# A change to a kernel

A Trainium2 kernel in raw Bass. Each change is traced through the code before it is run; then its result is given, and at the end why.

## The inputs

From the reference program:

~~~python
kernel_name = 'mk_hybrid_d1_jaxref_r4_1f7057'
~~~

The reference program's inputs, by name, type and shape:

~~~text
L0_attn_a_x: float32 [16, 512, 256]
L0_attn_a_Wq: float32 [256, 256]
L0_attn_a_bq: float32 [256]
L0_attn_a_Wk: float32 [256, 256]
L0_attn_a_bk: float32 [256]
L0_attn_a_Wv: float32 [256, 256]
L0_attn_a_bv: float32 [256]
L0_attn_a_Wo: float32 [256, 256]
L0_attn_a_bo: float32 [256]
L0_attn_b_Wqkv: float32 [256, 768]
L0_attn_b_Wo: float32 [256, 256]
L0_ffn_g_info: float32 [12, 2, 256]
L0_ffn_W_qkv: float32 [256, 768]
L0_ffn_W_proj: float32 [256, 256]
L0_ffn_b_proj: float32 [256]
~~~

## The kernel

This version passes the check below. Parts that the changes do not touch are left out, as marked.

~~~python
from contextlib import ExitStack
import concourse.bass as bass
from concourse import mybir
F32 = mybir.dt.float32
BF16 = mybir.dt.bfloat16
ALU = mybir.AluOpType
ACT = mybir.ActivationFunctionType
AX = mybir.AxisListType
P = 128
NB = 16
L = 512
D = 256
H = 16
DH = D // H
T = L // P
KT = D // P
G = 4
NG = H // G
REG = 5
XW = 32
EPS = 1e-5
PARTS = 6 * DH
MASK = PARTS
SHIFT = PARTS + 2
ROWS = PARTS + 4
VW = 32
AHEAD = 6
BIG = float(2.0 ** 100)
CAUSAL, SPLIT, ROTARY = "causal", "split", "rotary"
STAGES = [CAUSAL, SPLIT, ROTARY, SPLIT]
Q_BLOCKS = [0, 0, 0, 1, 1, 2]
K_BLOCKS = [0, 1, 2, 0, 1, 0]
TURNS = {
    1: ([("xt", 1, 0)], [("xt", 1, 1)]),
    2: ([("sh", 0, 1)], [("og", -1, 3)]),
    3: ([("xo", -1, 3)], [("ex", 0, 0)]),
    4: ([("qk", 1, 0)], [("qk", 1, 1)]),
    5: ([("qk", 1, 2)], [("qk", 1, 3)]),
    6: ([("sh", 0, 2)], [("og", 0, 0)]),
    7: ([("xo", 0, 0)], [("ex", 0, 1)]),
    8: ([("v", 1, 0)], [("v", 1, 1)]),
    9: ([("ot", -1, 0)], [("ot", -1, 1)]),
    10: ([("sh", 0, 3)], [("og", 0, 1)]),
    11: ([("xo", 0, 1)], [("ex", 0, 2)]),
    12: ([("out", -1, 0)], []),
    13: ([("out", -1, 1)], []),
    14: ([("sh", 1, 0)], [("og", 0, 2)]),
    15: ([("xo", 0, 2)], [("ex", 0, 3)]),
}
PREPARE = [("xt", 0), ("xt", 1), ("qk", 0), ("qk", 1), ("qk", 2), ("qk", 3), ("v", 0), ("v", 1)]
def finish_turns(kind):
    return ([("og", 3)] + ([("xo", 3)] if kind == SPLIT else [])
            + [("ot", 0), ("ot", 1), ("out", 0), ("out", 1)])
def chunks_of(slot):
    g, c, pair = slot // G, slot % G // 2, slot % 2
    return [(G * g + 2 * pair + i, c) for i in range(2)]
def values_of(slot):
    n = slot - 2
    return (0, n // T, n % T) if n >= 0 else (-1, NG - 1, T + n)
def turns_of(kind, b, slot, place=None):
    first, second = TURNS.get(slot, ([], []))
    turns = first + second if place is None else (first, second)[place]
    return [t for t in turns if b + t[1] < NB and (t[0] not in ("ex", "xo") or kind == SPLIT)]
def max_head(b, slot):
    h = slot + AHEAD
    off, h = (0, h) if h < H else (1, h - H)
    return (off, h) if b + off < NB else None
def key_start(kind, kt):
    return kt * P if kind == CAUSAL else 0
def chunk_offset(kind, kt):
    return (L - key_start(kind, kt - 1)) if kt % 2 else 0
class Batch:
    def __init__(self, s, n, turn=None):
        self.s, self.n, self.turn = s, n, turn
    def __add__(self, k):
        return Batch(self.s, self.n + k, self.turn)
    def index(self):
        return self.n if self.turn is None else self.turn * 2 + self.n
    def one(self):
        return bass.ds(self.index(), 1)
LOOPS = (NB - 2) // 2
def over_batches(eng, body):
    body(0)
    with eng.Fori(1, NB, 1) as b:
        body(b)
def wait_before(eng, sem, b, base, still=None):
    if not isinstance(b, int) or b + base:
        wait_reg(eng, sem, b + base, still)
def wait_reg(eng, sem, value, still=None):
    eng.wait_ge(sem, value)
    if still is not None and not isinstance(value, int):
        eng.sem_inc(still, 1)
class Count:
    def __init__(self, sem, labels, step=1):
        self.sem, self.step = sem, step
        self.at = {lab: (i + 1) * step for i, lab in enumerate(labels)}
        assert len(self.at) == len(labels)
    def after(self, B, *label):
        lab = lambda n: (B.s, n) + label
        if B.turn is None:
            return self.at[lab(B.n)]
        second = self.at[lab(B.n + 2)]
        d = self.at[lab(B.n + 4)] - second
        c = second - d
        assert c > 0 and all(self.at.get(lab(B.n + 2 * i), c) == c + d * i for i in range(LOOPS))
        return B.turn * d + c
    def wait(self, eng, B, *label, still=None):
        if B.turn is None and B.n < 0:
            return
        wait_reg(eng, self.sem, self.after(B, *label), still)
    def wait_earlier(self, eng, B, back, *label):
        v = self.after(B, *label) - self.step * back
        if B.turn is None and v <= 0:
            return
        eng.wait_ge(self.sem, v)
    def position(self, B, *label):
        return self.at[(B.s, B.n) + label] // self.step - 1
def steps_of(per_body, first=None, last=None):
    out = []
    for s, kind in enumerate(STAGES):
        if first:
            out += [(s, 0) + lab for lab in first(kind)]
        for b in range(NB):
            out += [(s, b + off) + lab for off, lab in per_body(kind, b)]
        if last:
            out += [(s, NB - 1) + lab for lab in last(kind)]
    return out
def hybrid_blocks(nc, x_in, w, consts, out):
    ctx = ExitStack()
    with ctx:
        def sb(name, shape, dt=F32):
            return ctx.enter_context(nc.sbuf_tensor(name, shape, dt))
        def ps(name, shape):
            return ctx.enter_context(nc.psum_tensor(name, shape, F32))
        def sem(name):
            return ctx.enter_context(nc.semaphore(name))
        xs = [x_in] + [nc.dram_tensor(f"x_after_{s}", (NB, L, D), F32, kind="Internal").ap() for s in range(3)] + [out]
        q_stack_d = nc.dram_tensor("q_stack_d", (NB, SHIFT, H, L), BF16, kind="Internal").ap()
        k_stack_d = nc.dram_tensor("k_stack_d", (NB, SHIFT, H, L), BF16, kind="Internal").ap()
        mask_d = nc.dram_tensor("mask_d", (4, NB * L), BF16, kind="Internal").ap()
# ... lines 141 to 171 left out
        q_stack = [sb(f"q_stack{i}", [P, H, L], BF16) for i in range(2)]
# ... lines 173 to 177 left out
        shift_rows = sb("shift_rows", [2 * G * T, P], BF16)
# ... lines 179 to 212 left out
        def turn_steps(kind, b):
            return [(off, (k, i)) for slot in range(H) for k, off, i in turns_of(kind, b, slot)]
        turn_args = (turn_steps, lambda kind: PREPARE + [("sh", 0)], finish_turns)
        turn_full = Count(sem("turn_full"), steps_of(*turn_args))
        turn_free = Count(sem("turn_free"), steps_of(*turn_args))
        def max_steps(kind, b):
            res = []
            for slot in range(H):
                m = max_head(b, slot)
                if m:
                    res += [(m[0], (m[1], t)) for t in range(T)]
                if kind == SPLIT and slot % G == 1:
                    res.append((0, ("extra", slot // G)))
            return res
        max_args = (max_steps, lambda kind: [(h, t) for h in range(AHEAD) for t in range(T)])
        sm_full = Count(sem("scores_full"), steps_of(*max_args))
        max_done = Count(sem("max_done"), steps_of(*max_args))
        chunks = (lambda kind, b: [(0, lab) for slot in range(H) for lab in chunks_of(slot)],)
        groups = (lambda kind, b: [(0, (g,)) for g in range(NG)],)
        tiles = (lambda kind, b: [(0, (g, kt)) for g in range(NG) for kt in range(T)],)
        st_full = Count(sem("scores_t_full"), steps_of(*chunks))
        exp_done = Count(sem("exp_done"), steps_of(*chunks))
        pv_done = Count(sem("pv_done"), steps_of(*tiles))
        o_taken = Count(sem("o_taken"), steps_of(*groups))
        o_inv = Count(sem("o_inv"), steps_of(*groups))
        o_scaled = Count(sem("o_scaled"), steps_of(*groups))
        def per_group_shift(kind, b):
            return [(off, (i,)) for slot in range(H) for k, off, i in turns_of(kind, b, slot) if k == "sh"]
        shift_args = (per_group_shift, lambda kind: [(0,)])
        shift_high = Count(sem("shift_high"), steps_of(*shift_args))
        shift_ready = Count(sem("shift_ready"), steps_of(*shift_args))
        shift_in = Count(sem("shift_in"), steps_of(*shift_args), 16)
        nexts = (lambda kind, b: [(1, ())] if b + 1 < NB else [], lambda kind: [()])
        x_loaded = Count(sem("x_loaded"), steps_of(*nexts), 16)
        bn_done = Count(sem("bn_done"), steps_of(*nexts))
        stats_done = Count(sem("stats_done"), steps_of(*nexts))
        eps_done = Count(sem("eps_done"), steps_of(*nexts))
        rstd_done = Count(sem("rstd_done"), steps_of(*nexts))
        xn_done = Count(sem("xn_done"), steps_of(*nexts))
        qx_done = Count(sem("qx_done"), steps_of(*nexts))
        q_in = Count(sem("q_in"), steps_of(*nexts), 16)
        k_in = Count(sem("k_in"), steps_of(*nexts), 16)
        def of_next(items):
            return (lambda kind, b: [(1, i) for i in items] if b + 1 < NB else [], lambda kind: list(items))
        split_steps = Count(sem("split_steps"), steps_of(*of_next([(j, i) for j in range(4) for i in range(4)])))
        rot_steps = Count(sem("rot_steps"), steps_of(*of_next([(j, i) for j in range(4) for i in range(3)])))
        parts_out = Count(sem("parts_out"), steps_of(*of_next([(j, i) for j in range(4) for i in range(6)])), 16)
        prevs = (lambda kind, b: [(-1, ())] if b else [], None, lambda kind: [()])
        res_loaded = Count(sem("res_loaded"), steps_of(*prevs), 16)
        res_biased = Count(sem("res_biased"), steps_of(*prevs))
        res_halves = (lambda kind, b: [(-1, (v,)) for v in range(2)] if b else [], None, lambda kind: [(0,), (1,)])
        res_done = Count(sem("res_done"), steps_of(*res_halves))
        stored = Count(sem("stored"), steps_of(lambda kind, b: [(-1, ())], None, lambda kind: [()]), 16)
        xmax_exp = Count(sem("extra_exp"), steps_of(lambda kind, b: [(0, (g,)) for g in range(NG)] if kind == SPLIT else []))
        extra_steps = Count(sem("extra_steps"), steps_of(
            lambda kind, b: [(0, (g, i)) for g in range(NG) for i in range(4)] if kind == SPLIT else []))
        consts_in = sem("consts_in")
        preset = sem("preset")
        masks_cleared = sem("masks_cleared")
        rotary_in = sem("rotary_in")
        c_x = sem("c_x"); c_bn = sem("c_bn"); c_stats = sem("c_stats"); c_eps = sem("c_eps")
        c_rstd = sem("c_rstd"); c_xn = sem("c_xn"); c_tr = sem("c_tr"); c_trc = sem("c_trc")
        c_q = sem("c_q"); c_prod = sem("c_prod"); c_sq = sem("c_sq"); c_dots = sem("c_dots")
        c_norm = sem("c_norm"); c_inv = sem("c_inv"); c_cos = sem("c_cos"); c_simb = sem("c_simb")
        c_sim = sem("c_sim"); c_ext = sem("c_ext"); c_all = sem("c_all"); c_step = sem("c_step")
        c_rows = sem("c_rows"); c_rt = sem("c_rt"); c_rtc = sem("c_rtc"); c_dram = sem("c_dram")
        c_masks = sem("c_masks"); g_step = sem("g_step")
        still = sem("passed")
        block = ctx.enter_context(nc.Block())
        def run_stage(eng, s, first, body, finish):
            first(Batch(s, 0))
            body(Batch(s, 0))
            with eng.Fori(0, LOOPS, 1) as i:
                body(Batch(s, 1, i))
                body(Batch(s, 2, i))
            body(Batch(s, NB - 1))
            finish(Batch(s, NB - 1))
        def stage_start(eng, s):
            if s:
                eng.wait_ge(stored.sem, 16 * (NB + 1) * s)
            else:
                eng.wait_ge(consts_in, 16 * len(loads))
                eng.wait_ge(preset, PRESETS)
        nothing = lambda B: None
        loads = []
        weights = {k: [(tile[k][:, :, :], w[f"{name}_{k}"].rearrange("(k p) n -> p k n", p=P))
# ... lines 299 to 310 left out
        PRESETS = 5 * 2 + 1 + 2
        QX_ROWS = PARTS
        @block.sync
        def _(sp):
            for dst, src in loads:
                sp.dma_start(dst, src).then_inc(consts_in, 16)
            stage_start(sp, 0)
            def load_x(B):
                xn_done.wait(sp, B + (-1), still=still)
                sp.dma_start(x_new[:, :, :],
                             xs[B.s][B.one()].rearrange("a (t p) d -> p (a t) d", p=P)).then_inc(x_loaded.sem, 16)
            def load_stack(B, q):
                kind = STAGES[B.s]
                tile, dram, blocks, here = ((q_stack, q_stack_d, Q_BLOCKS, q_in) if q
                                            else (k_stack, k_stack_d, K_BLOCKS, k_in))
                for j in ((0, 1) if q else (2, 3)):
                    split_steps.wait(sp, B, j, 3, still=still)
                    for i, part in enumerate(blocks):
                        row = DH * i + 8 * (j % 2)
                        sp.dma_start(dram[B.one(), row:row + 8].rearrange("a r h t -> (a r h) t"),
                                     parts[:, j, part, :]).then_inc(parts_out.sem, 16)
                parts_out.wait(sp, B, 1 if q else 3, 5, still=still)
                if B.n >= 2 or B.turn is not None:
                    st_full.wait(sp, B + (-2), H - 1, 1, still=still)
                    if q:
                        qx_done.wait(sp, B + (-2), still=still)
                rows = SHIFT if kind == SPLIT else PARTS
                sp.dma_start(tile[B.n % 2][0:rows, :, :],
                             dram[B.one(), 0:rows].rearrange("a r h t -> (a r) h t")).then_inc(here.sem, 16)
            def shift_dma(B, g):
                turn_free.wait(sp, B, "sh", g, still=still)
                sp.dma_start(q_stack[B.n % 2][SHIFT:SHIFT + 2, G * g:G * g + G, :],
                             shift_rows[:, :]).then_inc(shift_in.sem, 16)
            def load_residual(B):
                stored.wait(sp, B + (-1), still=still)
                sp.dma_start(x_res[:, :, :],
                             xs[B.s][B.one()].rearrange("a (t p) d -> p (a t) d", p=P)).then_inc(res_loaded.sem, 16)
            def store(B):
                res_done.wait(sp, B, 1, still=still)
                sp.dma_start(xs[B.s + 1][B.one()].rearrange("a (t p) d -> p (a t) d", p=P),
                             x_res[:, :, :]).then_inc(stored.sem, 16)
            def first(B):
                load_x(B)
                load_stack(B, True)
                load_stack(B, False)
                shift_dma(B, 0)
            def body(B):
                nxt = B.n + 1 < NB
                if nxt:
                    load_x(B + 1)
                if B.n:
                    load_residual(B + (-1))
                else:
                    sp.sem_inc(stored.sem, 16)
                shift_dma(B, 1)
                if nxt:
                    load_stack(B + 1, True)
                shift_dma(B, 2)
                if nxt:
                    load_stack(B + 1, False)
                shift_dma(B, 3)
                if B.n:
                    store(B + (-1))
                if nxt:
                    shift_dma(B + 1, 0)
            def finish(B):
                load_residual(B)
                store(B)
            n_class = 0
            for s, kind in enumerate(STAGES):
                if s:
                    stage_start(sp, s)
                if s == 1:
                    for dst, src in weights[ROTARY]:
                        sp.dma_start(dst, src).then_inc(rotary_in, 16)
                if kind == SPLIT:
                    base = NB * n_class
                    def class_batch(b, base=base):
                        wait_before(sp, c_xn, b, base, still)
                        sp.dma_start(x_new[:, :, :],
                                     xs[s][bass.ds(b, 1)].rearrange("a (t p) d -> p (a t) d", p=P)).then_inc(c_x, 16)
                    over_batches(sp, class_batch)
                    sp.wait_ge(c_rtc, n_class + 1)
                    sp.dma_start(mask_d.rearrange("k (b t) -> (k b) t", t=P).rearrange("(a c) t -> c a t", a=2),
                                 class_t[:, :, :]).then_inc(c_dram, 16)
                    sp.wait_ge(c_dram, 16 * (n_class + 1))
                    n = 0
                    for r in range(4):
                        dram = q_stack_d if r < 2 else k_stack_d
                        for h in range(H):
                            sp.dma_start(dram[:, MASK + r % 2, h, :],
                                         mask_d[r].rearrange("(b t) -> b t", b=NB)).then_inc(c_masks, 16)
                            n += 1
                    n_class += 1
                    sp.wait_ge(c_masks, 16 * n * n_class)
                run_stage(sp, s, first, body, finish)
            sp.wait_ge(stored.sem, 16 * (NB + 1) * len(STAGES))
        @block.gpsimd
        def _(pool):
# ... lines 410 to 414 left out
            def normalise(B):
                stats_done.wait(pool, B, still=still)
                nc.gpsimd.tensor_scalar(var_eps[:, :], mean_var[:, :, 1], EPS, None, ALU.add).then_inc(eps_done.sem, 1)
                eps_done.wait(pool, B, still=still)
                nc.gpsimd.tensor_tensor(rstd[:, :], var_eps[:, :], minus_half[:, 0:T], ALU.pow).then_inc(rstd_done.sem, 1)
                rstd_done.wait(pool, B, still=still)
                if B.n:
                    turn_full.wait(pool, B + (-1), "xt", 1, still=still)
                for t in range(T):
                    last = nc.gpsimd.tensor_scalar(xn[:, t, :], x_new[:, t, :], mean_var[:, t, 0:1],
                                                   rstd[:, t:t + 1], ALU.subtract, ALU.mult)
                last.then_inc(xn_done.sem, 1)
            def rotate(B, q):
                a, b = (0, 1) if q else (2, 3)
                turn_free.wait(pool, B, "qk", b, still=still)
                if q:
                    if B.n:
# ... lines 432 to 441 left out
            def split(B, j, src):
                if B.n:
                    parts_out.wait(pool, B + (-1), j, 5, still=still)
                nc.gpsimd.tensor_copy(parts[:, j, 0, :], src).then_inc(split_steps.sem, 1)
                split_steps.wait(pool, B, j, 0, still=still)
                nc.gpsimd.tensor_tensor(rest[:, :], src, parts[:, j, 0, :], ALU.subtract).then_inc(split_steps.sem, 1)
                split_steps.wait(pool, B, j, 1, still=still)
                nc.gpsimd.tensor_copy(parts[:, j, 1, :], rest[:, :]).then_inc(split_steps.sem, 1)
                split_steps.wait(pool, B, j, 2, still=still)
                nc.gpsimd.tensor_tensor(parts[:, j, 2, :], rest[:, :], parts[:, j, 1, :], ALU.subtract).then_inc(split_steps.sem, 1)
            def splits(B, q):
# ... lines 453 to 455 left out
                for m in range(2):
# ... lines 457 to 460 left out
                    else:
                        turn_free.wait(pool, B, "qk", j, still=still)
                        split(B, j, qk_f[:, j, :])
                        pool.sem_inc(rot_steps.sem, 3)
            def bias_residual(B):
                res_loaded.wait(pool, B, still=still)
                kind = STAGES[B.s]
                if kind == ROTARY:
                    pool.sem_inc(res_biased.sem, 1)
                else:
                    nc.gpsimd.tensor_tensor(x_res[:, :, :], x_res[:, :, :],
                                            o_bias[kind][:, :].unsqueeze(1).broadcast_to([P, T, D]),
                                            ALU.add).then_inc(res_biased.sem, 1)
            def first(B):
                normalise(B)
                splits(B, True)
                splits(B, False)
            def body(B):
                nxt = B.n + 1 < NB
                if nxt:
                    normalise(B + 1)
                if B.n:
                    bias_residual(B + (-1))
                if nxt:
                    splits(B + 1, True)
                    splits(B + 1, False)
            n_class = 0
            for s, kind in enumerate(STAGES):
# ... lines 489 to 512 left out
                run_stage(pool, s, first, body,
                          lambda B: bias_residual(B))
        @block.vector
        def _(dve):
            for i in range(2):
                nc.vector.memset(q_stack[i][PARTS:ROWS, :, :], 0.0).then_inc(preset, 1)
                nc.vector.memset(k_stack[i][PARTS:ROWS, :, :], 1.0).then_inc(preset, 1)
                nc.vector.memset(qx[i][0:QX_ROWS, :, :], 0.0).then_inc(preset, 1)
# ... lines 521 to 523 left out
            def statistics(B):
                x_loaded.wait(dve, B)
                for t in range(T):
                    last = nc.vector.bn_stats(bn[:, t, :], x_new[:, t, :])
                last.then_inc(bn_done.sem, 1)
                if B.n:
                    xn_done.wait(dve, B + (-1))
                bn_done.wait(dve, B, still=still)
                for t in range(T):
                    last = nc.vector.bn_aggr(mean_var[:, t, :], bn[:, t, :])
                last.then_inc(stats_done.sem, 1)
            def register_queries(B):
                if STAGES[B.s] == SPLIT:
                    q_in.wait(dve, B)
                    if B.n >= 2 or B.turn is not None:
                        sm_full.wait(dve, B + (-2), "extra", NG - 1)
                    nc.vector.tensor_copy(qx[B.n % 2][0:PARTS, :, 0:8],
                                          q_stack[B.n % 2][0:PARTS, :, 0:8]).then_inc(qx_done.sem, 1)
                else:
                    dve.sem_inc(qx_done.sem, 1)
            def maximum(B, h, t):
                kind = STAGES[B.s]
                if h % G == 0 and t == 0 and (h or B.n):
                    shift_ready.wait(dve, B + (0 if h else -1), (h // G - 1) % NG)
                sm_full.wait(dve, B, h, t)
                n = (t + 1) * P if kind == CAUSAL else L
                bank = sm[sm_full.position(B, h, t) % 2]
                nc.vector.tensor_reduce(neg_max[:, h % G, t:t + 1], bank[:, 0:n], AX.X, ALU.max,
                                        negate=True).then_inc(max_done.sem, 1)
            def shift(B, g):
                max_done.wait(dve, B, G * g + G - 1, T - 1)
                if g or B.n:
                    turn_full.wait(dve, B + (0 if g else -1), "sh", (g - 1) % NG)
                nm = neg_max[:, :, :].rearrange("p h t -> p (h t)")
                nc.vector.tensor_copy(shift_parts[:, 0, :], nm).then_inc(shift_high.sem, 1)
                shift_high.wait(dve, B, g)
                nc.vector.tensor_tensor(shift_parts[:, 1, :], nm, shift_parts[:, 0, :],
                                        ALU.subtract).then_inc(shift_ready.sem, 1)
            def extra_max(B, g):
                sm_full.wait(dve, B, "extra", g)
                if g or B.n:
                    xmax_exp.wait(dve, B + (0 if g else -1), (g - 1) % NG)
                bank = sm[sm_full.position(B, "extra", g) % 2]
                nc.vector.tensor_reduce(x_neg_max[:, :], bank[:, :], AX.X, ALU.max, negate=True).then_inc(max_done.sem, 1)
            def scale_output(B, g):
                turn_full.wait(dve, B, "og", g)
                if g or B.n:
                    o_scaled.wait(dve, B + (0 if g else -1), (g - 1) % NG)
                nc.vector.reciprocal(inv_sum[:, :], turn_heads[:, :, DH]).then_inc(o_inv.sem, 1)
                if B.n >= 2 or B.turn is not None:
                    turn_full.wait(dve, B + (-2), "ot", 1)
                o_inv.wait(dve, B, g)
                nc.vector.tensor_tensor(
                    att[B.n % 2][:, :, G * DH * g:G * DH * (g + 1)].rearrange("p t (h c) -> p t h c", h=G),
                    turn_heads[:, :, 0:DH].rearrange("p (t h) c -> p t h c", t=T),
                    inv_sum[:, :].rearrange("p (t h) -> p t h", t=T).unsqueeze(3).broadcast_to([P, T, G, DH]),
                    ALU.mult).then_inc(turn_free.sem, 1)
                turn_free.wait(dve, B, "og", g)
                dve.sem_inc(o_scaled.sem, 1)
            def mean_of_classes(B, g):
                turn_full.wait(dve, B, "xo", g)
                nc.vector.reciprocal(x_inv[0:REG, :], turn_heads[0:REG, 0:G, DH]).then_inc(extra_steps.sem, 1)
                extra_steps.wait(dve, B, g, 0)
                nc.vector.tensor_scalar(x_half[0:REG, :], x_inv[0:REG, :], 0.5, None, ALU.mult).then_inc(extra_steps.sem, 1)
                extra_steps.wait(dve, B, g, 1)
                nc.vector.tensor_tensor(x_out[0:REG, :, :], turn_heads[0:REG, 0:G, 0:DH],
                                        x_half[0:REG, :].unsqueeze(2).broadcast_to([REG, G, DH]), ALU.mult).then_inc(extra_steps.sem, 1)
                extra_steps.wait(dve, B, g, 2)
                reg = att[B.n % 2][0:REG, 0, G * DH * g:G * DH * (g + 1)]
                nc.vector.scalar_tensor_tensor(out=reg, in0=reg, scalar=0.5,
                                               in1=x_out[0:REG, :, :].rearrange("p h c -> p (h c)"),
                                               op0=ALU.mult, op1=ALU.add).then_inc(turn_free.sem, 1)
                turn_free.wait(dve, B, "xo", g)
                dve.sem_inc(extra_steps.sem, 1)
            def take_turn(B, k, i):
                kind = STAGES[B.s]
                if B.turn is None and B.n < 0:
                    turn_full.wait_earlier(dve, B, 0, k, i)
                    dve.sem_inc(turn_free.sem, 1)
                elif k == "v" and kind == CAUSAL:
                    turn_full.wait(dve, B, k, i)
                    if B.n >= 2 or B.turn is not None:
                        pv_done.wait(dve, B + (-2), NG - 1, T - 1)
                    for t in range(2):
                        last = nc.vector.tensor_tensor(
                            values[B.n % 2][:, 2 * i + t, :, 0:DH],
                            turn_ps[:, D * t:D * (t + 1)].rearrange("p (h c) -> p h c", h=H),
                            v_bias[:, :].rearrange("p (h c) -> p h c", h=H), ALU.add)
                    last.then_inc(turn_free.sem, 1)
                elif k == "sh":
                    turn_full.wait(dve, B, k, i)
                    if i or B.n:
                        shift_in.wait(dve, B + (0 if i else -1), (i - 1) % NG)
                    nc.vector.tensor_copy(shift_rows[:, :], turn_b[0:2 * G * T, :]).then_inc(turn_free.sem, 1)
                elif k == "og":
                    scale_output(B, i)
                elif k == "xo":
                    mean_of_classes(B, i)
                elif k == "out":
                    turn_full.wait(dve, B, k, i)
                    res_biased.wait(dve, B)
                    half = x_res[:, 2 * i:2 * i + 2, :].rearrange("p t d -> p (t d)")
                    nc.vector.tensor_tensor(half, turn_ps[:, :], half, ALU.add).then_inc(turn_free.sem, 1)
                    dve.wait_ge(turn_free.sem, turn_free.after(B, k, i))
                    dve.sem_inc(res_done.sem, 1)
            def first(B):
                statistics(B)
                if STAGES[B.s] == CAUSAL:
                    take_turn(B, "v", 0)
                    take_turn(B, "v", 1)
                for h in range(AHEAD):
                    for t in range(T):
                        maximum(B, h, t)
                    if h == G - 1:
                        shift(B, 0)
                take_turn(B, "sh", 0)
                register_queries(B)
            def body(B):
                kind = STAGES[B.s]
                if B.n + 1 < NB:
                    statistics(B + 1)
                for slot in range(H):
                    m = max_head(B.n, slot)
                    for place in range(2):
                        if m:
                            maximum(B + m[0], m[1], 2 * place)
                            maximum(B + m[0], m[1], 2 * place + 1)
                        if place == 0:
                            for k, off, i in turns_of(kind, B.n, slot, 0):
                                take_turn(B + off, k, i)
                    if kind == SPLIT and slot % G == 1:
                        extra_max(B, slot // G)
                    if m and m[1] % G == G - 1:
                        shift(B + m[0], m[1] // G)
                    for k, off, i in turns_of(kind, B.n, slot, 1):
                        take_turn(B + off, k, i)
                if B.n + 1 < NB:
                    register_queries(B + 1)
            def finish(B):
                for k, i in finish_turns(STAGES[B.s]):
                    take_turn(B, k, i)
            n_class = 0
            n_clear = 0
            for s, kind in enumerate(STAGES):
                if s:
                    stage_start(dve, s)
                if kind == ROTARY:
                    for i in range(2):
                        nc.vector.memset(q_stack[i][MASK:MASK + 2, :, :], 0.0).then_inc(masks_cleared, 1)
                if kind == SPLIT:
                    base = NB * n_class
# ... lines 675 to 713 left out
                    def link(ins):
                        steps[0] += 1
                        ins.then_inc(c_step, 1)
                        dve.wait_ge(c_step, STEPS * n_class + steps[0])
                    STEPS = 15
# ... lines 719 to 745 left out
        def _(act):
            stage_start(act, 0)
            nc.scalar.mul(q_bias[:, :], qk_bias[:, 0:KT], DH ** -0.5).then_inc(masks_cleared, 1)
            def exponential(B, h, c, i):
                kind = STAGES[B.s]
                st_full.wait(act, B, h, c)
                g = h // G
                if h % G == 0 and (g or B.n):
                    pv_done.wait(act, B + (0 if g else -1), (g - 1) % NG, 2 * c + 1)
                n = chunk_offset(kind, 2 * c + 1) + L - key_start(kind, 2 * c + 1)
                nc.scalar.activation(probs[c][:, h % G, 0:n], st[i][:, 0:n], ACT.Exp).then_inc(exp_done.sem, 1)
            def take_sums(B, g):
                pv_done.wait(act, B, g, T - 1)
                if g or B.n:
                    turn_full.wait(act, B + (0 if g else -1), "og", (g - 1) % NG)
                nc.scalar.copy(out_sums[:, :], o_ps[:, :]).then_inc(o_taken.sem, 1)
            def extra_exp(B, g):
                max_done.wait(act, B, "extra", g)
                if g or B.n:
                    turn_full.wait(act, B + (0 if g else -1), "ex", (g - 1) % NG)
                bank = sm[sm_full.position(B, "extra", g) % 2]
                nc.scalar.activation(x_probs[:, :], bank[:, :], ACT.Exp, bias=x_neg_max[:, :]).then_inc(xmax_exp.sem, 1)
            def take_turn(B, k, i):
                kind = STAGES[B.s]
                if B.turn is None and B.n < 0:
                    return
                if k == "xt":
                    turn_full.wait(act, B, k, i)
                    nc.scalar.copy(xn_t[:, i, :], turn_ps[:, :]).then_inc(turn_free.sem, 1)
                elif k == "qk":
                    turn_full.wait(act, B, k, i)
                    if B.n:
                        split_steps.wait(act, B + (-1), 3 if i > 1 else 1, 3)
                    scale = DH ** -0.5 if i < 2 else 1.0
                    if kind == CAUSAL:
                        bias = q_bias[:, i:i + 1] if i < 2 else qk_bias[:, i:i + 1]
                        nc.scalar.activation(qk_f[:, i, :], turn_ps[:, :], ACT.Identity, bias=bias,
                                             scale=scale).then_inc(turn_free.sem, 1)
                    else:
                        nc.scalar.activation(qk_f[:, i, :], turn_ps[:, :], ACT.Copy, scale=scale).then_inc(turn_free.sem, 1)
                elif k == "v" and kind != CAUSAL:
                    turn_full.wait(act, B, k, i)
                    if B.n >= 2 or B.turn is not None:
                        pv_done.wait(act, B + (-2), NG - 1, T - 1)
                    for t in range(2):
                        last = nc.scalar.copy(values[B.n % 2][:, 2 * i + t, :, 0:DH],
                                              turn_ps[:, D * t:D * (t + 1)].rearrange("p (h c) -> p h c", h=H))
                    last.then_inc(turn_free.sem, 1)
                elif k == "ot":
                    turn_full.wait(act, B, k, i)
                    nc.scalar.copy(att_t[:, i, :], turn_ps[:, :]).then_inc(turn_free.sem, 1)
                elif k == "ex":
                    turn_full.wait(act, B, k, i)
                    if i or B.n:
                        turn_full.wait(act, B + (0 if i else -1), "xo", (i - 1) % NG)
                    nc.scalar.copy(x_probs_t[:, :, :].rearrange("p t c -> p (t c)"), turn_ps[:, :]).then_inc(turn_free.sem, 1)
            def first(B):
                if B.s == 0:
                    act.wait_ge(masks_cleared, 1)
                for k, i in PREPARE:
                    take_turn(B, k, i)
            def body(B):
                kind = STAGES[B.s]
                for slot in range(H):
                    if kind == SPLIT and slot % G == 2:
                        extra_exp(B, slot // G)
                    off, g, kt = values_of(slot)
                    for place, (h, c) in enumerate(chunks_of(slot)):
                        exponential(B, h, c, place)
                        if place and kt == T - 1 and B.n + off >= 0:
                            take_sums(B + off, g)
                        for k, o, i in turns_of(kind, B.n, slot, place):
                            take_turn(B + o, k, i)
            def finish(B):
                take_sums(B, NG - 1)
                for k, i in finish_turns(STAGES[B.s]):
                    take_turn(B, k, i)
            n_class = 0
            for s, kind in enumerate(STAGES):
                if s:
                    stage_start(act, s)
                if kind == SPLIT:
                    base = NB * n_class
                    def class_batch(b, base=base):
                        act.wait_ge(c_tr, b + (base + 1))
                        nc.scalar.copy(xn_t[:, :, :].rearrange("p k t -> p (k t)"), st[1][:, :]).then_inc(c_trc, 1)
                        act.wait_ge(c_prod, b + (base + 1))
                        wait_before(act, c_norm, b, base)
                        nc.scalar.activation(square.rearrange("p t d -> p (t d)"), st[0][:, :], ACT.Square).then_inc(c_sq, 1)
                    over_batches(act, class_batch)
                    n_class += 1
                run_stage(act, s, first, body, finish)
        @block.tensor
        def _(pe):
            stage_start(pe, 0)
            def score_rows(kind, shifted):
                return ROWS if shifted else (SHIFT if kind == SPLIT else PARTS)
            def max_tiles(B, h, tiles, slot_in_group):
                kind = STAGES[B.s]
                if h == 0 and 0 in tiles:
                    q_in.wait(pe, B)
                    k_in.wait(pe, B)
                r = score_rows(kind, False)
                q, k = q_stack[B.n % 2], k_stack[B.n % 2]
                for t in tiles:
                    max_done.wait_earlier(pe, B, 2, h, t)
                    if t == 1 and slot_in_group is not None:
                        xmax_exp.wait(pe, *slot_in_group)
                    n = (t + 1) * P if kind == CAUSAL else L
                    bank = sm[sm_full.position(B, h, t) % 2]
                    last = nc.tensor.matmul(bank[:, 0:n], q[0:r, h, t * P:(t + 1) * P], k[0:r, h, 0:n],
                                            start=True, stop=kind != CAUSAL)
                    if kind == CAUSAL:
                        last = nc.tensor.matmul(bank[:, t * P:(t + 1) * P], ident_b[:, :], causal_qk[:, :],
                                                start=False, stop=True)
                    last.then_inc(sm_full.sem, 1)
            def extra_tile(B, g):
                qx_done.wait(pe, B)
                max_done.wait_earlier(pe, B, 2, "extra", g)
                bank = sm[sm_full.position(B, "extra", g) % 2]
                for i in range(G):
                    h = G * g + i
                    last = nc.tensor.matmul(bank[XW * i:XW * (i + 1), :], qx[B.n % 2][0:SHIFT, h, :],
                                            k_stack[B.n % 2][0:SHIFT, h, :], start=True, stop=True)
                last.then_inc(sm_full.sem, 1)
            def scores_t(B, h, c, i):
                kind = STAGES[B.s]
                if h % G == 0 and c == 0:
                    shift_in.wait(pe, B, h // G)
                if kind == ROTARY and B.n == 0 and h == 0:
                    pe.wait_ge(masks_cleared, 3)
# ... lines 877 to 887 left out
            def output_sums(B, g, kt):
                kind = STAGES[B.s]
                exp_done.wait(pe, B, G * g + G - 1, kt // 2)
                if g == 0 and kt == 0:
                    turn_free.wait(pe, B, "v", 1)
                if kt == 0 and (g or B.n):
                    o_taken.wait(pe, B + (0 if g else -1), (g - 1) % NG)
                q0, off = key_start(kind, kt), chunk_offset(kind, kt)
                for h in range(G):
                    last = nc.tensor.matmul(o_ps[VW * h:VW * (h + 1), q0:L], values[B.n % 2][:, kt, G * g + h, :],
                                            probs[kt // 2][:, h, off:off + L - q0], start=kt == 0, stop=kt == T - 1)
                last.then_inc(pv_done.sem, 1)
            def turn(B, k, i):
                kind = STAGES[B.s]
                if B.turn is None and B.n < 0:
                    turn_free.wait_earlier(pe, B, 1, k, i)
                    pe.sem_inc(turn_full.sem, 1)
                    return
# ... lines 906 to 911 left out
                elif k == "og":
                    o_taken.wait(pe, B, i)
                turn_free.wait_earlier(pe, B, 1, k, i)
                if k == "xt":
                    for t in range(T):
# ... lines 917 to 953 left out
            def first(B):
                for k, i in PREPARE:
                    turn(B, k, i)
                for h in range(AHEAD):
                    max_tiles(B, h, range(T), None)
                turn(B, "sh", 0)
            def body(B):
                kind = STAGES[B.s]
                for slot in range(H):
                    m = max_head(B.n, slot)
                    after_extra = (B, slot // G) if kind == SPLIT and slot % G == 2 else None
                    def max_tile(t):
                        if m:
                            max_tiles(B + m[0], m[1], [t], after_extra)
                    def turns(place):
                        for k, off, i in turns_of(kind, B.n, slot, place):
                            turn(B + off, k, i)
                    (h0, c), (h1, _) = chunks_of(slot)
                    off, g, kt = values_of(slot)
                    scores_t(B, h0, c, 0)
                    max_tile(0)
                    turns(0)
                    max_tile(1)
                    scores_t(B, h1, c, 1)
                    max_tile(2)
                    if B.n + off >= 0:
                        output_sums(B + off, g, kt)
                    turns(1)
                    max_tile(3)
                    if kind == SPLIT and slot % G == 1:
                        extra_tile(B, slot // G)
            def finish(B):
                output_sums(B, NG - 1, T - 2)
                output_sums(B, NG - 1, T - 1)
                for k, i in finish_turns(STAGES[B.s]):
                    turn(B, k, i)
            n_class = 0
            for s, kind in enumerate(STAGES):
# ... lines 992 to 995 left out
                if kind == SPLIT:
# ... lines 997 to 1016 left out
                    nc.tensor.transpose(turn_b, rows[:, 0:P], ident_b[:, :])
                    nc.tensor.transpose(turn_b2, rows[:, P:2 * P], ident_b[:, :]).then_inc(c_rt, 1)
                    n_class += 1
                run_stage(pe, s, first, body, finish)
def kernel(**inputs):
# ... lines 1022 to 1026 left out
    def by_feature(m):
        return m.reshape(D, H, DH).transpose(0, 2, 1).reshape(D, D)
    def columns(v):
        return v.reshape(H, DH).transpose(1, 0).reshape(KT, P).transpose(1, 0)
    def on_all(v):
        return np.broadcast_to(v.reshape(1, D), (P, D))
    w = {}
    for kind, q, k, v, o in (
        (CAUSAL, a["L0_attn_a_Wq"].T, a["L0_attn_a_Wk"].T, a["L0_attn_a_Wv"].T, a["L0_attn_a_Wo"].T),
        (SPLIT, *np.split(a["L0_ffn_W_qkv"], 3, axis=1), a["L0_ffn_W_proj"]),
        (ROTARY, *np.split(a["L0_attn_b_Wqkv"], 3, axis=1), a["L0_attn_b_Wo"]),
    ):
# ... lines 1039 to 1061 left out
    def put(name, value):
        value = np.ascontiguousarray(value)
        arrays[name] = value
        return nc.dram_tensor(name, value.shape, mybir.dt.from_np(value.dtype), kind="ExternalInput").ap()
# ... lines 1066 to 1068 left out
    out = nc.dram_tensor("out", (NB, L, D), F32, kind="ExternalOutput").ap()
# ... lines 1070 to 1073 left out
~~~

## The check

Each version is built for the chip and then run in the instruction-level simulator with its race detector on. The run must end, and the outputs must be finite and agree with the reference within bounds. A version can fail by a data race, a semaphore race, a deadlock, NaN or inf, wrong values, a read of memory that it has not written, or a refusal by the build. The simulator fills memory that was never written with NaN and refuses most reads of bytes that still belong to an earlier tile.

## Change 1, to the kernel above

~~~diff
--- before.py
+++ after.py
@@ -32,10 +32,10 @@
 K_BLOCKS = [0, 1, 2, 0, 1, 0]
 TURNS = {
     1: ([("xt", 1, 0)], [("xt", 1, 1)]),
-    2: ([("sh", 0, 1)], [("og", -1, 3)]),
-    3: ([("xo", -1, 3)], [("ex", 0, 0)]),
-    4: ([("qk", 1, 0)], [("qk", 1, 1)]),
-    5: ([("qk", 1, 2)], [("qk", 1, 3)]),
+    2: ([("sh", 0, 1)], [("qk", 1, 0)]),
+    3: ([("qk", 1, 1)], [("og", -1, 3)]),
+    4: ([("qk", 1, 2)], [("qk", 1, 3)]),
+    5: ([("xo", -1, 3)], [("ex", 0, 0)]),
     6: ([("sh", 0, 2)], [("og", 0, 0)]),
     7: ([("xo", 0, 0)], [("ex", 0, 1)]),
     8: ([("v", 1, 0)], [("v", 1, 1)]),
@@ -235,7 +235,6 @@
         pv_done = Count(sem("pv_done"), steps_of(*tiles))
         o_taken = Count(sem("o_taken"), steps_of(*groups))
         o_inv = Count(sem("o_inv"), steps_of(*groups))
-        o_scaled = Count(sem("o_scaled"), steps_of(*groups))
         def per_group_shift(kind, b):
             return [(off, (i,)) for slot in range(H) for k, off, i in turns_of(kind, b, slot) if k == "sh"]
         shift_args = (per_group_shift, lambda kind: [(0,)])
@@ -250,22 +249,20 @@
         rstd_done = Count(sem("rstd_done"), steps_of(*nexts))
         xn_done = Count(sem("xn_done"), steps_of(*nexts))
         qx_done = Count(sem("qx_done"), steps_of(*nexts))
-        q_in = Count(sem("q_in"), steps_of(*nexts), 16)
-        k_in = Count(sem("k_in"), steps_of(*nexts), 16)
         def of_next(items):
             return (lambda kind, b: [(1, i) for i in items] if b + 1 < NB else [], lambda kind: list(items))
+        q_in = [Count(sem(f"q_in{g}"), steps_of(*nexts), 16) for g in range(NG)]
+        k_in = [Count(sem(f"k_in{g}"), steps_of(*nexts), 16) for g in range(NG)]
         split_steps = Count(sem("split_steps"), steps_of(*of_next([(j, i) for j in range(4) for i in range(4)])))
         rot_steps = Count(sem("rot_steps"), steps_of(*of_next([(j, i) for j in range(4) for i in range(3)])))
         parts_out = Count(sem("parts_out"), steps_of(*of_next([(j, i) for j in range(4) for i in range(6)])), 16)
         prevs = (lambda kind, b: [(-1, ())] if b else [], None, lambda kind: [()])
         res_loaded = Count(sem("res_loaded"), steps_of(*prevs), 16)
         res_biased = Count(sem("res_biased"), steps_of(*prevs))
-        res_halves = (lambda kind, b: [(-1, (v,)) for v in range(2)] if b else [], None, lambda kind: [(0,), (1,)])
-        res_done = Count(sem("res_done"), steps_of(*res_halves))
         stored = Count(sem("stored"), steps_of(lambda kind, b: [(-1, ())], None, lambda kind: [()]), 16)
         xmax_exp = Count(sem("extra_exp"), steps_of(lambda kind, b: [(0, (g,)) for g in range(NG)] if kind == SPLIT else []))
         extra_steps = Count(sem("extra_steps"), steps_of(
-            lambda kind, b: [(0, (g, i)) for g in range(NG) for i in range(4)] if kind == SPLIT else []))
+            lambda kind, b: [(0, (g, i)) for g in range(NG) for i in range(3)] if kind == SPLIT else []))
         consts_in = sem("consts_in")
         preset = sem("preset")
         masks_cleared = sem("masks_cleared")
@@ -335,25 +332,21 @@
                     if q:
                         qx_done.wait(sp, B + (-2), still=still)
                 rows = SHIFT if kind == SPLIT else PARTS
-                sp.dma_start(tile[B.n % 2][0:rows, :, :],
-                             dram[B.one(), 0:rows].rearrange("a r h t -> (a r) h t")).then_inc(here.sem, 16)
-            def shift_dma(B, g):
-                turn_free.wait(sp, B, "sh", g, still=still)
-                sp.dma_start(q_stack[B.n % 2][SHIFT:SHIFT + 2, G * g:G * g + G, :],
-                             shift_rows[:, :]).then_inc(shift_in.sem, 16)
+                for g in range(NG):
+                    sp.dma_start(tile[B.n % 2][0:rows, G * g:G * (g + 1), :],
+                                 dram[B.one(), 0:rows, G * g:G * (g + 1)].rearrange("a r h t -> (a r) h t")).then_inc(here[g].sem, 16)
             def load_residual(B):
                 stored.wait(sp, B + (-1), still=still)
                 sp.dma_start(x_res[:, :, :],
                              xs[B.s][B.one()].rearrange("a (t p) d -> p (a t) d", p=P)).then_inc(res_loaded.sem, 16)
             def store(B):
-                res_done.wait(sp, B, 1, still=still)
+                turn_free.wait(sp, B, "out", 1, still=still)
                 sp.dma_start(xs[B.s + 1][B.one()].rearrange("a (t p) d -> p (a t) d", p=P),
                              x_res[:, :, :]).then_inc(stored.sem, 16)
             def first(B):
                 load_x(B)
                 load_stack(B, True)
                 load_stack(B, False)
-                shift_dma(B, 0)
             def body(B):
                 nxt = B.n + 1 < NB
                 if nxt:
@@ -362,17 +355,12 @@
                     load_residual(B + (-1))
                 else:
                     sp.sem_inc(stored.sem, 16)
-                shift_dma(B, 1)
                 if nxt:
                     load_stack(B + 1, True)
-                shift_dma(B, 2)
                 if nxt:
                     load_stack(B + 1, False)
-                shift_dma(B, 3)
                 if B.n:
                     store(B + (-1))
-                if nxt:
-                    shift_dma(B + 1, 0)
             def finish(B):
                 load_residual(B)
                 store(B)
@@ -534,7 +522,8 @@
                 last.then_inc(stats_done.sem, 1)
             def register_queries(B):
                 if STAGES[B.s] == SPLIT:
-                    q_in.wait(dve, B)
+                    for g in range(NG):
+                        q_in[g].wait(dve, B)
                     if B.n >= 2 or B.turn is not None:
                         sm_full.wait(dve, B + (-2), "extra", NG - 1)
                     nc.vector.tensor_copy(qx[B.n % 2][0:PARTS, :, 0:8],
@@ -568,7 +557,7 @@
             def scale_output(B, g):
                 turn_full.wait(dve, B, "og", g)
                 if g or B.n:
-                    o_scaled.wait(dve, B + (0 if g else -1), (g - 1) % NG)
+                    turn_free.wait(dve, B + (0 if g else -1), "og", (g - 1) % NG)
                 nc.vector.reciprocal(inv_sum[:, :], turn_heads[:, :, DH]).then_inc(o_inv.sem, 1)
                 if B.n >= 2 or B.turn is not None:
                     turn_full.wait(dve, B + (-2), "ot", 1)
@@ -578,10 +567,11 @@
                     turn_heads[:, :, 0:DH].rearrange("p (t h) c -> p t h c", t=T),
                     inv_sum[:, :].rearrange("p (t h) -> p t h", t=T).unsqueeze(3).broadcast_to([P, T, G, DH]),
                     ALU.mult).then_inc(turn_free.sem, 1)
-                turn_free.wait(dve, B, "og", g)
-                dve.sem_inc(o_scaled.sem, 1)
             def mean_of_classes(B, g):
                 turn_full.wait(dve, B, "xo", g)
+                turn_free.wait(dve, B, "og", g)
+                if g or B.n:
+                    turn_free.wait(dve, B + (0 if g else -1), "xo", (g - 1) % NG)
                 nc.vector.reciprocal(x_inv[0:REG, :], turn_heads[0:REG, 0:G, DH]).then_inc(extra_steps.sem, 1)
                 extra_steps.wait(dve, B, g, 0)
                 nc.vector.tensor_scalar(x_half[0:REG, :], x_inv[0:REG, :], 0.5, None, ALU.mult).then_inc(extra_steps.sem, 1)
@@ -593,8 +583,6 @@
                 nc.vector.scalar_tensor_tensor(out=reg, in0=reg, scalar=0.5,
                                                in1=x_out[0:REG, :, :].rearrange("p h c -> p (h c)"),
                                                op0=ALU.mult, op1=ALU.add).then_inc(turn_free.sem, 1)
-                turn_free.wait(dve, B, "xo", g)
-                dve.sem_inc(extra_steps.sem, 1)
             def take_turn(B, k, i):
                 kind = STAGES[B.s]
                 if B.turn is None and B.n < 0:
@@ -624,8 +612,6 @@
                     res_biased.wait(dve, B)
                     half = x_res[:, 2 * i:2 * i + 2, :].rearrange("p t d -> p (t d)")
                     nc.vector.tensor_tensor(half, turn_ps[:, :], half, ALU.add).then_inc(turn_free.sem, 1)
-                    dve.wait_ge(turn_free.sem, turn_free.after(B, k, i))
-                    dve.sem_inc(res_done.sem, 1)
             def first(B):
                 statistics(B)
                 if STAGES[B.s] == CAUSAL:
@@ -765,6 +751,10 @@
                     turn_full.wait(act, B + (0 if g else -1), "ex", (g - 1) % NG)
                 bank = sm[sm_full.position(B, "extra", g) % 2]
                 nc.scalar.activation(x_probs[:, :], bank[:, :], ACT.Exp, bias=x_neg_max[:, :]).then_inc(xmax_exp.sem, 1)
+            def shift_dma(B, g):
+                turn_free.wait(act, B, "sh", g)
+                act.dma_start(q_stack[B.n % 2][SHIFT:SHIFT + 2, G * g:G * g + G, :],
+                              shift_rows[:, :]).then_inc(shift_in.sem, 16)
             def take_turn(B, k, i):
                 kind = STAGES[B.s]
                 if B.turn is None and B.n < 0:
@@ -804,6 +794,7 @@
                     act.wait_ge(masks_cleared, 1)
                 for k, i in PREPARE:
                     take_turn(B, k, i)
+                shift_dma(B, 0)
             def body(B):
                 kind = STAGES[B.s]
                 for slot in range(H):
@@ -816,6 +807,10 @@
                             take_sums(B + off, g)
                         for k, o, i in turns_of(kind, B.n, slot, place):
                             take_turn(B + o, k, i)
+                        if place:
+                            for k, o, i in turns_of(kind, B.n, slot, 0):
+                                if k == "sh":
+                                    shift_dma(B + o, i)
             def finish(B):
                 take_sums(B, NG - 1)
                 for k, i in finish_turns(STAGES[B.s]):
@@ -842,9 +837,9 @@
                 return ROWS if shifted else (SHIFT if kind == SPLIT else PARTS)
             def max_tiles(B, h, tiles, slot_in_group):
                 kind = STAGES[B.s]
-                if h == 0 and 0 in tiles:
-                    q_in.wait(pe, B)
-                    k_in.wait(pe, B)
+                if h % G == 0 and 0 in tiles:
+                    q_in[h // G].wait(pe, B)
+                    k_in[h // G].wait(pe, B)
                 r = score_rows(kind, False)
                 q, k = q_stack[B.n % 2], k_stack[B.n % 2]
                 for t in tiles:
~~~

### Trace

1. Hunks in order.
 - TURNS: qk(1,0) moves to slot 2, qk(1,1) and og(-1,3) to slot 3, qk(1,2)/qk(1,3) to slot 4, xo(-1,3)/ex(0,0) to slot 5. All use the shared `turn_ps`.
 - `o_scaled` and `res_done` go. `q_in` and `k_in` become lists of four Counts. `extra_steps` has 3 labels per group.
 - SP: `load_stack` issues four DMAs per stack, one per head group. `store` waits on `turn_free`. `shift_dma` leaves.
 - DVE: `register_queries` waits on four `q_in`. `scale_output` and `mean_of_classes` wait on `turn_free`. The trailing waits and increments go.
 - ACT: issues `shift_dma`.
 - PE: `max_tiles` waits for group h // G at h = 0, 4, 8, 12.

2. Turn order. Could the shared bank be overwritten early? PE runs `turn_free.wait_earlier(pe, B, 1, k, i)` before each turn, so turn n+1 starts only after increment n. PE, DVE and ACT all walk `turns_of` over the same table. For batch 0, og(-1,3) and xo(-1,3) are dummies: PE waits and increments `turn_full`, DVE waits and increments `turn_free`, ACT returns. `take_sums(B-1, 3)` runs at slot 1 (n = -1), before og at slot 3, and `take_sums(B, 0)` at slot 5 waits for that og. The order holds.

3. Could the new turn order deadlock? In slot 2, DVE serves sh(0,1), whose shift at head 7 was done in slot 1. ACT then serves qk(1,0), needing `split_steps` of batch B, produced earlier. In slot 3 qk(1,1) is freed by ACT and og by DVE. In slot 5 xo(-1,3) precedes ex(0,0), which waits for exactly that xo. `extra_exp(B,1)` in slot 6 needs the ex of slot 5. No cycle appears in the printed lines; the xt and qk bodies of `turn` are partly left out.

4. Counts in the loop. Is `after` still linear? Bodies 0 to 14 have equal turn lists, so labels two batches apart differ by a constant, the -1 offsets included. `extra_steps` has three increments (reciprocal, tensor_scalar, tensor_tensor) against range(3), and every one is waited before the next. The counts match.

5. Removed semaphores. `store` waits for `turn_free` of ("out", 1). PE's chain orders out 0 before out 1, so both halves of `x_res` are finished. `scale_output` waits for og of g-1 before rewriting `inv_sum`. `mean_of_classes` waits for og of g, which wrote `att`, and for xo of g-1, which read `x_out`. Every hazard named here has its wait.

6. `shift_dma` on ACT. Is `shift_rows` stable and `shift_in` strict? ACT waits `turn_free` "sh" g. DVE's next sh copy first waits `shift_in` of i-1, so only one such DMA is in flight. In slot 2 it is issued after qk(1,0), in slots 6, 10 and 14 after place 1. PE's `scores_t` needs group 1 at slot 4, group 2 at 8, group 3 at 12 and the next batch's group 0 at slot 0. In `first` it follows PREPARE while PE runs sh 0 without needing ACT. The Trainium skill's DMA page allows a plain copy issued from ACT. Sound.

7. Data in the stacks. Does any reader precede its group's DMA? Head slot + 6 is maxed at `slot`, so group 2 starts at slot 2 and group 3 at slot 6. `scores_t` reaches heads 8 and 12 at slots 8 and 12; `extra_tile` reaches them at slots 9 and 13. `register_queries` waits for all four. Rewriting tile B % 2 for batch B+2 waits `st_full` of (B, 15, 1), issued at slot 15. If every wait means what it names, the bytes are safe.

8. Does every wait mean what it names? Take `k_in[3]` in CAUSAL, batch 0 and batch 1. The DMA of batch 0 brings 16 increments, batch 1's brings 16 more. PE waits `k_in[3]` >= 16 first at head 12, in body 0, slot 6. In the passing code PE waited for the whole batch-0 stack at head 0, inside `first`, before it could run any qk turn of batch 1. That wait separated the increments of the two batches.

9. What now holds back batch 1's group-3 DMA? SP runs `load_stack(B + 1, False)` after `split_steps` of (1, 3, 3) and `parts_out` of (1, 3, 5). Those rest on `turn_free` of qk 2 and 3 for batch 1, which PE issues in slot 4 of body 0. PE has by then waited groups 0 (head 0), 1 (head 4) and 2 (head 8, slot 2), but not group 3, which comes at slot 6. The remaining SP guards, `st_full` and `qx_done` of B-2+1 = -1, are skipped for batch 1, and later name batch B-1. `load_x` waits `xn_done`, the residual waits `stored` of older batches. None names group 3 of batch B.

10. Is there another observer of group 3? For `q_in[3]` in SPLIT, DVE's `register_queries(B)` waits for all groups before body B's sh turn, and that turn precedes qk; this closes `q_in` in SPLIT alone. Elsewhere `register_queries` only increments `qx_done`. Nothing waits `k_in[3]` early in any stage. For q in CAUSAL the qk(1,1) turn in slot 3 is enough to let the batch-1 load follow.

11. Can SP's queue order close this? Both DMAs leave the same SP queue. The DMA page of the Trainium skill says completion is not FIFO per issuing engine, and that with two DMAs in flight on one semaphore a wait can pass through the later one's engine increments while the earlier has not landed. It asks for one semaphore per in-flight slot. Here both tile parities share `k_in[3]`. So PE's wait for 16 in slot 6 can be met partly by batch 1's increments, and in a middle trip the same happens with 16(B+1). `parts_out` stays closed, since group 0's wait still implies SP passed `parts_out` of that batch.

12. Weighing. In time the batch-0 DMA would nearly always be finished long before, so finite, right values are likely; the defect lies in the ordering. The split into four semaphores separates groups but not consecutive batches of group 3. The forecast is a semaphore race on `q_in[3]`/`k_in[3]`, met first in the CAUSAL stage. The remaining doubt is whether the detector accepts two DMAs of one queue as ordered. Turn order, shift DMA and removed semaphores give no fault.

Verdict before the run: it fails with a semaphore race (chance of passing: 36 in 100).

### Result

The version failed with a semaphore race.

~~~text
SemaphoreRace: SP (I-645) increments semaphore 126:k_in3 from 272 to 288 and is not ordered after PE (I-15398)'s wait for it >= 272, which can be met by SP (I-604) (incremented it to 272) and also by this update: on hardware the wait may pass after either.
~~~

## Trying a fix

Steps 8 to 11 found this fault. In `k_in[3]`, 272 is 16 times 17, hence SPLIT batch 0, and 288 is batch 1: I-604 and I-645 increment, PE's I-15398 waits. Step 12 expected CAUSAL first; step 9's missing guard is the same.

~~~diff
--- before.py
+++ after.py
@@ -334,4 +334,6 @@
                 rows = SHIFT if kind == SPLIT else PARTS
                 for g in range(NG):
+                    if g == NG - 1:
+                        sm_full.wait(sp, B + (-1), G * g, 0, still=still)
                     sp.dma_start(tile[B.n % 2][0:rows, G * g:G * (g + 1), :],
                                  dram[B.one(), 0:rows, G * g:G * (g + 1)].rearrange("a r h t -> (a r) h t")).then_inc(here[g].sem, 16)
~~~

PE's head-12 matmul increments `sm_full` after both group-3 waits, so SP's next group-3 DMAs come after them. PE alone increments `sm_full`, in order, and label (12, 0) recurs evenly in the loop. PE reaches head 12 in slot 6 without the next batch's stacks, needed from slot 10, so no cycle shows. Groups 0 to 2 are waited before the qk turns. What remains is a hidden fault in the moved turns or ACT's DMAs; passing is likely. Chance of passing: 82 in 100.

The patched version passed the check.

The run confirms that ordering SP's group-3 loads after PE's head-12 matmul cures the fault for the check; it was not run on a chip. It does not show that `q_in[3]` was exposed: step 10 closes it in SPLIT, and no message names it. Given up is overlap: group 3 of the next batch, and SP's work queued behind it, waits for slot 6. Under the rule stated below, a lighter order would also do: SP waiting on `here[g]` for the count of the batch before. That was not run. The four-way split stays. Groups 0 to 2 need no mending.

## Why change 1 failed

For a wait for at least a count, an uncounted increment is safe when it is ordered after the wait, or after the increments that the wait counted. Before the change, PE waited for the whole stack at head 0, before the qk turns that release the next load.

A chip is likely unharmed. Before the batch-1 load SP waits for the full `parts_out` of that batch. Those stores have 128 rows on both sides, hence 16 engines. The Trainium skill's DMA page says each semaphore write lands only after every earlier write from its engine. Batch 0's load would thus have landed before batch 1's was issued. Not run.

On a chip. Only the checker objects to this; by the code and the pages no harm to the result on a chip follows (not run).

The trace in hindsight. Steps 8 and 9 decided it.

Step 12, "met first in the CAUSAL stage", is false for the reported pair, which is in SPLIT. Why no CAUSAL pair was named stays unexplained.

Step 11, "can be met partly by batch 1's increments", agrees with the message for the SPLIT pair. By the code and the pages it does not hold for a chip: it omits the full `parts_out` wait between the two loads, with the ordered semaphore writes of the same page.

The result settles step 12's doubt: one SP queue does not order the pair for the checker. The patched version's pass shows that the added wait does. Steps 3, 9 and 10 touch partly unprinted `turn` or `splits`.

To carry over. When one load semaphore is split per group and the later groups are waited for later, check for each new semaphore that the next batch's increment is ordered after this batch's wait, or after the increments which that wait counted, especially if the turns that release the next load were moved earlier.
